# A change to a kernel

A Trainium2 kernel in Tile for eight cores. Each change is traced through the code before it is run; then its result is given, and at the end why.

## The inputs

From the reference program:

~~~python
kernel_name = 'mk_vit_tower_d1_tok_img1024_r4_361add'
~~~

The reference program's inputs, by name, type and shape, before any split over the cores:

~~~text
x: bfloat16 [16, 1, 1024, 256]
L0_tok_W1: bfloat16 [256, 128]
L0_tok_b1: bfloat16 [128]
L0_tok_W2: bfloat16 [128, 1]
L0_tok_b2: bfloat16 [1]
L0_attn_W_k: bfloat16 [256, 256]
L0_attn_W_v: bfloat16 [256, 256]
L0_attn_W_q: bfloat16 [256, 256]
L0_ffn_W1: bfloat16 [8, 1024, 256]
L0_ffn_b1: bfloat16 [8, 1024]
L0_ffn_W2: bfloat16 [8, 256, 1024]
L0_ffn_b2: bfloat16 [8, 256]
~~~

## The kernel

This version passes the check below.

~~~python
import concourse.bass as bass
import concourse.tile as tile
from concourse import mybir
from concourse.libnrt import PhysicalAddress, get_dma_mask_from_physical, logical_to_physical_core_id
from concourse.masks import make_identity
F32 = mybir.dt.float32
BF = mybir.dt.bfloat16
AF = mybir.ActivationFunctionType
OP = mybir.AluOpType
ET = mybir.EngineType
T = 16
D = 256
NH = 16
HW = 1024
def input_shard_spec():
    c = ("core_a", "core_b", "hbm")
    return {
        "x": (None, None, c, None),
        "L0_ffn_W1": (c, None, None),
        "L0_ffn_b1": (c, None),
        "L0_ffn_W2": (c, None, None),
        "L0_ffn_b2": (c, None),
    }
def kernel(tc, ins, outs):
    nc = tc.nc
    x = ins["x"]
    out = outs[0]
    PE, ACT, DVE, POOL = nc.tensor, nc.scalar, nc.vector, nc.gpsimd
    BATCHES = [(0, 3), (3, 6), (6, 9), (9, 11), (11, 12), (12, 13), (13, 14), (14, 15), (15, 16)]
    GROUPS = [(0, 2), (2, 4), (4, 6), (6, 8), (8, 10), (10, 12), (12, 14), (14, 15), (15, 16)]
    from contextlib import ExitStack
    with ExitStack() as es:
        es.enter_context(nc.allow_low_precision(reason="bf16 state and activations"))
        cp = es.enter_context(tc.sbuf_pool(name="const", bufs=1))
        sp = es.enter_context(tc.sbuf_pool(name="state", bufs=2))
        wp = es.enter_context(tc.sbuf_pool(name="work", bufs=2))
        xs = cp.tile([128, T, D], BF, name="xs")
        xv = x[:, 0, :, :].rearrange("t b d -> b t d")
        wn = cp.tile([128, 3, 2, D], BF, name="wn")
        w1 = cp.tile([128, 8, D], BF, name="w1")
        w2 = cp.tile([128, 2, 1024], BF, name="w2")
        b1 = cp.tile([128, 8], BF, name="b1")
        b2 = cp.tile([1, D], BF, name="b2")
        def ldx(eng, i):
            eng.dma_start(out=xs[:, 4 * i:4 * i + 4, :], in_=xv[:, 4 * i:4 * i + 4, :])
        def ldw(eng, i):
            nm = ("L0_attn_W_k", "L0_attn_W_q", "L0_attn_W_v")[i]
            eng.dma_start(out=wn[:, i], in_=ins[nm][:, :].rearrange("(c p) d -> p c d", p=128))
        ident = cp.tile([128, 128], BF, name="ident")
        nident = cp.tile([128, 128], BF, name="nident")
        eps = cp.tile([128, 1], F32, name="eps")
        sel = cp.tile([128, 128], BF, name="sel")
        mhalf = cp.tile([128, 4], F32, name="mhalf")
        scr = cp.tile([128, 1], F32, name="scr")
        wT = cp.tile([128, 2, 3 * D], BF, name="wT")
        xnT = cp.tile([128, 2, T * 128], BF, name="xnT")
        qs = cp.tile([128, T, D], BF, name="qs")
        kn = cp.tile([128, T, D], BF, name="kn")
        mg = cp.tile([128, 3 * D], BF, name="mg")
        mall = cp.tile([128, 8, 3 * D], BF, name="mall")
        ybuf = cp.tile([128, T, D], BF, name="ybuf")
        recv = cp.tile([128, 7, T, D], BF, name="recv")
        hbuf = cp.tile([128, T, D], BF, name="hbuf")
        st = cp.tile([128, T, 6], F32, name="st")
        mv = cp.tile([128, T, 2], F32, name="mv")
        rs = cp.tile([128, T], F32, name="rs")
        ks = cp.tile([128, T, 32], F32, name="ks")
        st2 = cp.tile([128, T, 6], F32, name="st2")
        mv2 = cp.tile([128, T, 2], F32, name="mv2")
        ve2 = cp.tile([128, T], F32, name="ve2")
        rs2 = cp.tile([128, T], F32, name="rs2")
        nb2 = cp.tile([128, T], F32, name="nb2")
        w2T = cp.tile([128, 8, D], BF, name="w2T")
        kb = cp.tile([128, T, D], BF, name="kb")
        kr = cp.tile([128, T, 32], BF, name="kr")
        cs = cp.tile([1, D], F32, name="cs")
        chi = cp.tile([1, D], F32, name="chi")
        clo = cp.tile([1, D], BF, name="clo")
        groups = [list(range(8))]
        es.enter_context(tc.manual_schedule(engines={ET.PE, ET.Activation, ET.DVE, ET.Pool}))
        for i in range(2):
            nc.sync.dma_start(out=xs[:, 2 * i:2 * i + 2, :], in_=xv[:, 2 * i:2 * i + 2, :])
        ldw(nc.scalar, 0)
        ldx(nc.sync, 1)
        ldx(nc.scalar, 2)
        ldw(nc.sync, 2)
        ldx(nc.sync, 3)
        ldw(nc.sync, 1)
        nc.sync.dma_start(out=w2[:], in_=ins["L0_ffn_W2"][0].rearrange("(c p) o -> p c o", p=128))
        nc.sync.dma_start(out=w1[:], in_=ins["L0_ffn_W1"][0].rearrange("(c p) d -> p c d", p=128))
        nc.sync.dma_start(out=b1[:], in_=ins["L0_ffn_b1"][0].rearrange("(c p) -> p c", p=128))
        nc.sync.dma_start(out=b2[:], in_=ins["L0_ffn_b2"][:, :])
        DVE.memset(eps[:], 1e-5)
        ACT.activation(scr[:], eps[:], AF.Sqrt)
        make_identity(nc, ident[:])
        DVE.tensor_scalar(nident[:], ident[:], -1.0, None, OP.mult)
        POOL.memset(sel[:], 0.0)
        POOL.memset(sel[0:2, :], 1.0)
        POOL.memset(mhalf[:], -0.5)
        POOL.memset(mg[:, 2 * D:], 0.0)
        def recipk(b):
            kf = ks[:, 4 * b:4 * b + 4, :].rearrange("p t n -> p (t n)")
            DVE.tensor_scalar(kf, kf, 1e-6, None, OP.add)
            DVE.reciprocal(kr[:, 4 * b:4 * b + 4, :].rearrange("p t n -> p (t n)"), kf)
        def knmul(b):
            DVE.tensor_tensor(
                kn[:, 4 * b:4 * b + 4, :].rearrange("p t (c j n) -> p (t c) j n", c=2, j=8),
                kb[:, 4 * b:4 * b + 4, :].rearrange("p t (c j n) -> p (t c) j n", c=2, j=8),
                kr[:, 4 * b:4 * b + 4, :].rearrange("p t (c n) -> p (t c) n", c=2).unsqueeze(2).broadcast_to([128, 8, 8, NH]),
                OP.mult)
        with tc.psum_pool(name="ps0", bufs=2) as p0:
            def wtrans(m, eng):
                for kc in range(2):
                    pt = p0.tile([128, 2, 2, 128], BF, name="pt")
                    for c in range(2):
                        PE.transpose(pt[:, 0, c, :], wn[:, m, c, kc * 128:(kc + 1) * 128], ident[:])
                    o_ = wT[:, kc, m * D:(m + 1) * D].rearrange("p (c j n) -> p c j n", c=2, j=8)
                    i_ = pt[:, 0].rearrange("p c (n j) -> p c j n", j=8)
                    if eng is ACT:
                        ACT.copy(o_, i_)
                    else:
                        DVE.tensor_copy(o_, i_)
            POOLXN = (3, 5, 7, 9, 11)
            POOLSQ = (1, 2, 3, 4)
            pks = {}
            xns = {}
            sqs = {}
            def d1(u):
                for t in (2 * u, 2 * u + 1):
                    DVE.bn_stats(st[:, t, :], xs[:, t, :])
                for t in (2 * u, 2 * u + 1):
                    DVE.bn_aggr(mv[:, t, :], st[:, t, :])
                ACT.activation(rs[:, 2 * u:2 * u + 2], mv[:, 2 * u:2 * u + 2, 1], AF.Sqrt, bias=eps[:, 0:1])
            def d2(u):
                DVE.reciprocal(rs[:, 2 * u:2 * u + 2], rs[:, 2 * u:2 * u + 2])
                for t in (2 * u, 2 * u + 1):
                    xn = wp.tile([128, D], BF, name="xn", bufs=6)
                    if t in POOLXN:
                        xc = wp.tile([128, D], F32, name="xc")
                        POOL.tensor_tensor(xc[:], xs[:, t, :], mv[:, t, 0:1].broadcast_to([128, D]), OP.subtract)
                        POOL.tensor_tensor(xn[:], xc[:], rs[:, t:t + 1].broadcast_to([128, D]), OP.mult)
                    else:
                        DVE.tensor_scalar(xn[:], xs[:, t, :], mv[:, t, 0:1], rs[:, t:t + 1], OP.subtract, OP.mult)
                    xns[t] = xn
            def x1(u):
                t0 = 2 * u
                pt = p0.tile([128, 2, 2, 128], BF, name="pt")
                for i in range(2):
                    for kc in range(2):
                        PE.transpose(pt[:, i, kc, :], xns[t0 + i][:, kc * 128:(kc + 1) * 128], ident[:])
                ACT.copy(xnT[:, :, t0 * 128:(t0 + 2) * 128].rearrange("p k (i b) -> p i k b", i=2), pt[:])
            def proj(u, m):
                pk = p0.tile([128, 2, D], F32, name="pk", bufs=3)
                for i in range(2):
                    t = 2 * u + i
                    for kc in range(2):
                        PE.matmul(pk[:, i, :], xnT[:, kc, t * 128:(t + 1) * 128], wT[:, kc, m * D:(m + 1) * D], start=kc == 0, stop=kc == 1)
                return pk
            def kcopy(u):
                ACT.copy(kb[:, 2 * u:2 * u + 2, :], pks[u][:])
            def sqr(u):
                sqs[u] = wp.tile([128, 2, D], BF, name="sq", bufs=4)
                kv = kb[:, 2 * u:2 * u + 2, :]
                (POOL if u in POOLSQ else DVE).tensor_tensor(sqs[u][:], kv, kv, OP.mult)
            def knorm(b):
                kp = p0.tile([128, 128], F32, name="kp", bufs=1)
                for i in range(2):
                    sv = sqs[2 * b + i][:].rearrange("p t (c j n) -> p j t c n", c=2, j=8)
                    for j in range(8):
                        PE.matmul(kp[:, i * 64:(i + 1) * 64].rearrange("p (t c n) -> p t c n", t=2, c=2), ident[:], sv[:, j], start=j == 0 and i == 0, stop=j == 7, skip_group_check=True)
                kf = ks[:, 4 * b:4 * b + 4, :].rearrange("p t n -> p (t n)")
                ACT.activation(kf, kp[:], AF.Sqrt)
            def m_trans(u):
                p = p0.tile([128, 2, 2, 128], BF, name="pt")
                for c in range(2):
                    for hc in range(2):
                        PE.transpose(p[:, c, hc, :], w2[:, hc, (2 * u + c) * 128:(2 * u + c + 1) * 128], ident[:])
                DVE.tensor_copy(w2T[:, 2 * u:2 * u + 2, :].rearrange("p c (h o) -> p c h o", h=2), p[:])
            warm = p0.tile([128, 512], F32, name="warm", bufs=1)
            for i in range(24):
                PE.matmul(warm[:, 0:128], ident[:], nident[:], start=True, stop=True, skip_group_check=True)
            d1(0)
            wtrans(0, ACT)
            d1(1)
            for u in range(8):
                d2(u)
                if u + 2 < 8:
                    d1(u + 2)
                x1(u)
                if u >= 1:
                    pks[u - 1] = proj(u - 1, 0)
                if u >= 2:
                    kcopy(u - 2)
                if u >= 3:
                    sqr(u - 3)
                if u == 5:
                    knorm(0)
                    wtrans(2, DVE)
                if u == 7:
                    knorm(1)
            pks[7] = proj(7, 0)
            sqr(5)
            wtrans(1, DVE)
            kcopy(6)
            recipk(0)
            kcopy(7)
            sqr(6)
            knorm(2)
            sqr(7)
            knmul(0)
            m_trans(0)
            knorm(3)
            q0 = proj(0, 1)
            DVE.tensor_copy(qs[:, 0:2, :], q0[:])
            m_trans(1)
            m_trans(2)
            m_trans(3)
        ACT.activation(scr[:], eps[:], AF.Silu)
        p1 = es.enter_context(tc.psum_pool(name="p1", bufs=1))
        S = [None, None]
        Q = {}
        dps = {}
        def bj(ap):
            return ap.rearrange("p (j n) -> p j n", j=8).unsqueeze(2).broadcast_to([128, 8, 8, NH])
        def v4(ap):
            return ap.rearrange("p (j i n) -> p j i n", j=8, i=8)
        def vproj(t):
            for h in range(2):
                d = p1.tile([128, 128], F32, name=f"dps{h}")
                for kc in range(2):
                    PE.matmul(d[:], xnT[:, kc, t * 128:(t + 1) * 128], wT[:, kc, 2 * D + h * 128:2 * D + (h + 1) * 128], start=kc == 0, stop=(kc == 1 and t == 0), skip_group_check=True)
                dps[t, h] = d
        qp = {}
        def qproj(u):
            p = p1.tile([128, 2, D], F32, name="qp")
            for i in range(2):
                t = 2 * u + i
                for kc in range(2):
                    PE.matmul(p[:, i, :], xnT[:, kc, t * 128:(t + 1) * 128], wT[:, kc, D:2 * D], start=kc == 0, stop=kc == 1)
            qp[u] = p
        def qcopy(u):
            ACT.copy(qs[:, 2 * u:2 * u + 2, :], qp[u][:])
        sqp = {}
        sls = {}
        def qred(t, h):
            if h == 0:
                sqp[t] = p1.tile([128, D], F32, name="sqp")
            for j in range(8):
                PE.matmul(sqp[t][:, h * 128:(h + 1) * 128], ident[:], Q[t, h][:, j * 128:(j + 1) * 128], start=(h == 0 and j == 0), stop=j == 7, skip_group_check=True)
        def silu(t):
            sl = wp.tile([128, D], BF, name="sl")
            sc = wp.tile([128, D], BF, name="sc")
            src = sqp[t][:].rearrange("p (c i n) -> p c i n", c=2, i=8)
            ACT.activation(sl[:].rearrange("p (c n i) -> p c i n", c=2, i=8), src, AF.Silu)
            ACT.copy(sc[:].rearrange("p (c n i) -> p c i n", c=2, i=8), src)
            sls[t] = (sl, sc)
        os_ = {}
        def post_o(t):
            os_[t] = wp.tile([128, D], BF, name="o")
            DVE.tensor_tensor(os_[t][:], sls[t][0][:], sls[t][1][:], OP.mult)
        def post_h(t):
            DVE.tensor_tensor(hbuf[:, t, :], os_[t][:], xs[:, t, :], OP.add)
        def post_s(t):
            DVE.bn_stats(st2[:, t, :], hbuf[:, t, :])
        def post_a(t):
            DVE.bn_aggr(mv2[:, t, :], st2[:, t, :])
        def group_of(t):
            for (a, b) in GROUPS:
                if a <= t < b:
                    return a, b
        def post_v(t):
            a, b = group_of(t)
            if t == b - 1:
                DVE.tensor_scalar(ve2[:, a:b], mv2[:, a:b, 1], 1e-5, None, OP.add)
                power(a, b)
        def post_n(t):
            a, b = group_of(t)
            if t == a:
                DVE.scalar_tensor_tensor(nb2[:, a:b], mv2[:, a:b, 0], -1.0, rs2[:, a:b], OP.mult, OP.mult)
        def power(a, b):
            POOL.tensor_tensor(rs2[:, a:b], ve2[:, a:b], mhalf[:, 0:b - a], OP.pow)
        hns = {}
        pts = {}
        hTs = {}
        zs = {}
        def hnorm(t, eng):
            hn = wp.tile([128, D], BF, name="hn")
            if eng is DVE:
                DVE.tensor_scalar(hn[:], hbuf[:, t, :], mv2[:, t, 0:1], rs2[:, t:t + 1], OP.subtract, OP.mult)
            else:
                ACT.activation(hn[:], hbuf[:, t, :], AF.Identity, bias=nb2[:, t:t + 1], scale=rs2[:, t:t + 1])
            hns[t] = hn
        def htrans(t):
            pt = p1.tile([128, 4, 2, 128], BF, name="pt")
            for kc in range(2):
                PE.transpose(pt[:, 0, kc, :], hns[t][:, kc * 128:(kc + 1) * 128], ident[:])
            pts[t] = pt
        def hcopy(t):
            hT = wp.tile([128, 2, 128], BF, name="hT")
            ACT.copy(hT[:], pts[t][:, 0])
            hTs[t] = hT
        def zmm(t):
            g = t // 2
            z = p1.tile([128, 512], F32, name="z")[:, 0:D]
            PE.matmul(z, ident[:], hbuf[:, t, :], start=True, stop=False)
            PE.matmul(z, sel[:], mall[:, g, 2 * D:], start=False, stop=False)
            for kc in range(2):
                PE.matmul(z, hTs[t][:, kc, :], mall[:, g, kc * D:(kc + 1) * D], start=False, stop=kc == 1)
            zs[t] = z
        def ycopy(t):
            ACT.copy(ybuf[:, t, :], zs[t])
        P = {}
        U = {}
        dd = {}
        A = {}
        def mulP(t, h):
            P[h] = wp.tile([128, HW], BF, name=f"P{h}", bufs=1)
            for c in range(2):
                r = slice(c * 512, (c + 1) * 512)
                k = kn[:, t, h * 128 + c * 64:h * 128 + (c + 1) * 64].rearrange("p (j n) -> p j n", j=4).unsqueeze(2).broadcast_to([128, 4, 8, NH])
                DVE.tensor_tensor(P[h][:, r].rearrange("p (j i n) -> p j i n", j=4, i=8), S[h][:, r].rearrange("p (j i n) -> p j i n", j=4, i=8), k, OP.mult)
        def red(t, h):
            for j in range(8):
                PE.matmul(dps[t, h][:], nident[:], P[h][:, j * 128:(j + 1) * 128], start=False, stop=j == 7, skip_group_check=True)
        def delta(t, h):
            dd[h] = wp.tile([128, 128], BF, name=f"d{h}")
            ACT.copy(dd[h][:], dps[t, h][:])
        def mulU(t, h):
            U[h] = wp.tile([128, HW], BF, name=f"U{h}")
            DVE.tensor_tensor(
                v4(U[h][:]), dd[h][:].rearrange("p (i n) -> p i n", i=8).unsqueeze(1).broadcast_to([128, 8, 8, NH]),
                bj(kn[:, t, h * 128:(h + 1) * 128]), OP.mult)
        def addS():
            for c in range(2):
                A[0, c] = p1.tile([128, 512], F32, name=f"A{c}")
                PE.matmul(A[0, c][:], ident[:], S[0][:, c * 512:(c + 1) * 512], start=True, stop=False)
        def addU():
            for c in range(2):
                PE.matmul(A[0, c][:], ident[:], U[0][:, c * 512:(c + 1) * 512], start=False, stop=True)
        def addV():
            A[1] = wp.tile([128, HW], BF, name="A1")
            DVE.tensor_tensor(A[1][:], S[1][:], U[1][:], OP.add)
        def tanh(t, h):
            Sn = sp.tile([128, HW], BF, name=f"S{h}", bufs=3)
            if t == 0:
                ACT.activation(Sn[:], U[h][:], AF.Tanh)
            elif h == 0:
                for c in range(2):
                    ACT.activation(Sn[:, c * 512:(c + 1) * 512], A[0, c][:], AF.Tanh)
            else:
                for c in range(2):
                    ACT.activation(Sn[:, c * 512:(c + 1) * 512], A[1][:, c * 512:(c + 1) * 512], AF.Tanh)
            S[h] = Ss[t, h] = Sn
        Ss = {}
        def mulQ(t, h, eng):
            Q[t, h] = wp.tile([128, HW], BF, name=f"Q{h}", bufs=3)
            eng.tensor_tensor(v4(Q[t, h][:]), v4(Ss[t, h][:]), bj(qs[:, t, h * 128:(h + 1) * 128]), OP.mult)
        def m_mm(hc):
            p = p1.tile([128, 512], F32, name=f"A{hc}")
            for c in range(8):
                PE.matmul(p[:, 0:D], w1[:, c, hc * 128:(hc + 1) * 128], w2T[:, c, :], start=c == 0, stop=c == 7)
            ACT.copy(mg[:, hc * D:(hc + 1) * D], p[:, 0:D])
        pb = {}
        def m_bias():
            pb[0] = p1.tile([128, 512], F32, name="z")
            for c in range(8):
                PE.matmul(pb[0][0:1, 0:D], b1[:, c:c + 1], w2T[:, c, :], start=c == 0, stop=c == 7)
        def m_bias2():
            DVE.tensor_tensor(cs[:], pb[0][0:1, 0:D], b2[:], OP.add)
            DVE.tensor_copy(mg[0:1, 2 * D:], cs[:])
            DVE.tensor_copy(chi[:], mg[0:1, 2 * D:])
            DVE.tensor_tensor(clo[:], cs[:], chi[:], OP.subtract)
            nc.sync.dma_start(out=mg[1:2, 2 * D:], in_=clo[:])
        with tc.collective(replica_groups=groups, shared_outs=[mall[:], recv[:]], sems=1 + len(BATCHES)) as cc:
            def m_send():
                cc.remote_dma_broadcast_einops(mall[:], mg[:], remote_sem=cc.sems[0], repeat="R p f -> S p R f")
                cc.wait_inc(cc.sems[0], 16, acquire=[mall[:]])
            def send(bi):
                t0, t1 = BATCHES[bi]
                sem = cc.sems[1 + bi]
                for arm in tc.SwitchCoreId([ET.Pool, ET.SP], n=256):
                    rank = arm.logical % 8
                    node = arm.node_id_4
                    base = arm.logical - rank
                    phys = [logical_to_physical_core_id(base + r, node) for r in range(8)]
                    if rank != 0:
                        dst = PhysicalAddress.from_phys(phys[0])
                        cc.remote_dma(
                            recv[:, rank - 1, t0:t1, :], ybuf[:, t0:t1, :], remote_sem=sem,
                            pid=dst.pnc, routing_id=dst.rid,
                            dma_engine_mask=get_dma_mask_from_physical(phys[rank], phys[0]))
                    else:
                        inc = sum(bin(get_dma_mask_from_physical(phys[r], phys[0])).count("1") for r in range(1, 8))
                        cc.wait_inc(sem, inc, acquire=[recv[:, :, t0:t1, :]])
                        ov = out[t0:t1].rearrange("t b d -> b t d")
                        nc.sync.dma_start(out=ov[0:128], in_=ybuf[:, t0:t1, :])
                        for t in range(t0, t1):
                            nc.sync.dma_start(out=out[t, 128:].rearrange("(r p) d -> p r d", p=128), in_=recv[:, :, t, :])
            done = [0]
            QDVE = (9,)
            def do_y(u):
                ycopy(u)
                if u == BATCHES[done[0]][1] - 1:
                    send(done[0])
                    done[0] += 1
            vproj(0)
            for t in range(T):
                last = t == T - 1
                hn_t, hc_t, y_t = t - 5, t - 6, t - 6
                if t > 0:
                    mulP(t, 0)
                    red(t, 0)
                if t >= 3:
                    post_a(t - 3)
                if hn_t >= 0:
                    post_n(hn_t)
                if hc_t >= 0:
                    htrans(hc_t)
                if t > 0:
                    mulP(t, 1)
                    red(t, 1)
                    addS()
                if t >= 3:
                    post_v(t - 3)
                if t >= 2:
                    silu(t - 2)
                delta(t, 0)
                if hc_t >= 0:
                    hcopy(hc_t)
                if hn_t >= 0:
                    hnorm(hn_t, ACT)
                if 1 <= t <= 7:
                    qcopy(t)
                delta(t, 1)
                if y_t >= 1:
                    do_y(y_t - 1)
                if t >= 2:
                    post_o(t - 2)
                mulU(t, 0)
                if t >= 2:
                    post_h(t - 2)
                mulU(t, 1)
                if t > 0:
                    addU()
                    addV()
                if t - 1 in QDVE:
                    mulQ(t - 1, 1, DVE)
                if t >= 2:
                    post_s(t - 2)
                if t in (0, 2, 4):
                    recipk(t // 2 + 1)
                if t in (1, 3, 5):
                    knmul(t // 2 + 1)
                tanh(t, 0)
                tanh(t, 1)
                if t == 0:
                    m_mm(0)
                    m_mm(1)
                    m_bias()
                if t == 1:
                    m_bias2()
                mulQ(t, 0, DVE if last else POOL)
                if t not in QDVE:
                    mulQ(t, 1, DVE if last else POOL)
                if hc_t >= 0:
                    zmm(hc_t)
                if t + 1 < T:
                    vproj(t + 1)
                if t <= 6:
                    qproj(t + 1)
                if t == 1:
                    m_send()
                if t >= 1:
                    qred(t - 1, 0)
                    qred(t - 1, 1)
            htrans(10)
            post_a(13)
            post_v(13)
            hnorm(11, DVE)
            silu(14)
            do_y(9)
            hcopy(10)
            zmm(10)
            htrans(11)
            post_o(14)
            post_h(14)
            qred(15, 0)
            qred(15, 1)
            post_s(14)
            do_y(10)
            hcopy(11)
            zmm(11)
            post_a(14)
            silu(15)
            post_v(14)
            hnorm(12, DVE)
            htrans(12)
            post_o(15)
            post_h(15)
            hnorm(13, DVE)
            post_s(15)
            hcopy(12)
            do_y(11)
            post_a(15)
            zmm(12)
            post_v(15)
            htrans(13)
            hnorm(14, DVE)
            hcopy(13)
            do_y(12)
            zmm(13)
            htrans(14)
            hnorm(15, DVE)
            hcopy(14)
            do_y(13)
            zmm(14)
            htrans(15)
            hcopy(15)
            do_y(14)
            zmm(15)
            do_y(15)
~~~

## The check

Each version is built for the chip and then run in the instruction-level simulator with its race detector on. The run must end, and the outputs must be finite and agree with the reference within bounds. A version can fail by a data race, a semaphore race, a deadlock, NaN or inf, wrong values, a read of memory that it has not written, or a refusal by the build. The simulator fills memory that was never written with NaN and refuses most reads of bytes that still belong to an earlier tile. Tile gives a tile its slot at its first write; tiles of one tag take their slots in the order in which the code first writes them, while other ready work may be reordered; a deadlock over slots is found when the kernel is built. The race detector takes semaphore waits and drains, with what follows from them, as order. Queue order serves between TensorE's matmuls and transposes, except in the row-tile case below; on another engine it does not order a compute instruction's write after an earlier compute instruction's read, whatever the distance. It also counts as data races, when nothing orders them, two engines on one PSUM bank and 32-partition quadrant, reads included; two matmuls from different row tiles of one tiling mode into one bank and quadrant; and two Pool instructions in which different Q7 cores both read or both write the same 16 partitions, the cores being counted from each operand's start partition. A wait on an engine's compute instruction covers its earlier compute instructions. Most reads of SBUF or PSUM bytes last written under another tensor's name are refused, padding included.

## Change 1, to the kernel above

~~~diff
--- before.py
+++ after.py
@@ -54,11 +54,17 @@
         scr = cp.tile([128, 1], F32, name="scr")
         wT = cp.tile([128, 2, 3 * D], BF, name="wT")
         xnT = cp.tile([128, 2, T * 128], BF, name="xnT")
+        cdiag = cp.tile([128, 128], BF, name="cdiag")
+        coff = cp.tile([128, 128], BF, name="coff")
+        dg = cp.tile([128, T, 128], BF, name="dg")
+        sd = cp.tile([128, T], F32, name="sd")
+        wr = cp.tile([128, 2, 3 * D], BF, name="wr")
         qs = cp.tile([128, T, D], BF, name="qs")
         kn = cp.tile([128, T, D], BF, name="kn")
         mg = cp.tile([128, 3 * D], BF, name="mg")
         mall = cp.tile([128, 8, 3 * D], BF, name="mall")
         ybuf = cp.tile([128, T, D], BF, name="ybuf")
+        xT = ybuf[:].rearrange("p t d -> p (t d)").rearrange("p (k b) -> p k b", k=2)
         recv = cp.tile([128, 7, T, D], BF, name="recv")
         hbuf = cp.tile([128, T, D], BF, name="hbuf")
         st = cp.tile([128, T, 6], F32, name="st")
@@ -73,16 +79,14 @@
         w2T = cp.tile([128, 8, D], BF, name="w2T")
         kb = cp.tile([128, T, D], BF, name="kb")
         kr = cp.tile([128, T, 32], BF, name="kr")
-        cs = cp.tile([1, D], F32, name="cs")
-        chi = cp.tile([1, D], F32, name="chi")
         clo = cp.tile([1, D], BF, name="clo")
         groups = [list(range(8))]
         es.enter_context(tc.manual_schedule(engines={ET.PE, ET.Activation, ET.DVE, ET.Pool}))
         for i in range(2):
             nc.sync.dma_start(out=xs[:, 2 * i:2 * i + 2, :], in_=xv[:, 2 * i:2 * i + 2, :])
         ldw(nc.scalar, 0)
-        ldx(nc.sync, 1)
-        ldx(nc.scalar, 2)
+        ldx(nc.scalar, 1)
+        ldx(nc.sync, 2)
         ldw(nc.sync, 2)
         ldx(nc.sync, 3)
         ldw(nc.sync, 1)
@@ -94,13 +98,15 @@
         ACT.activation(scr[:], eps[:], AF.Sqrt)
         make_identity(nc, ident[:])
         DVE.tensor_scalar(nident[:], ident[:], -1.0, None, OP.mult)
+        POOL.memset(coff[:], -1.0 / D)
+        DVE.tensor_tensor(cdiag[:], ident[:], coff[:], OP.add)
         POOL.memset(sel[:], 0.0)
         POOL.memset(sel[0:2, :], 1.0)
         POOL.memset(mhalf[:], -0.5)
         POOL.memset(mg[:, 2 * D:], 0.0)
         def recipk(b):
             kf = ks[:, 4 * b:4 * b + 4, :].rearrange("p t n -> p (t n)")
-            DVE.tensor_scalar(kf, kf, 1e-6, None, OP.add)
+            DVE.scalar_tensor_tensor(ks[:, 4 * b:4 * b + 4, :], sd[:, 4 * b:4 * b + 4].unsqueeze(2).broadcast_to([128, 4, 32]), 1e-6, ks[:, 4 * b:4 * b + 4, :], OP.mult, OP.add)
             DVE.reciprocal(kr[:, 4 * b:4 * b + 4, :].rearrange("p t n -> p (t n)"), kf)
         def knmul(b):
             DVE.tensor_tensor(
@@ -108,113 +114,173 @@
                 kb[:, 4 * b:4 * b + 4, :].rearrange("p t (c j n) -> p (t c) j n", c=2, j=8),
                 kr[:, 4 * b:4 * b + 4, :].rearrange("p t (c n) -> p (t c) n", c=2).unsqueeze(2).broadcast_to([128, 8, 8, NH]),
                 OP.mult)
+        def diag(t, eng):
+            if eng is POOL:
+                POOL.tensor_tensor(dg[:, t, :], ident[:], rs[:, t:t + 1].broadcast_to([128, 128]), OP.mult)
+            else:
+                DVE.tensor_scalar(dg[:, t, :], ident[:], rs[:, t:t + 1], None, OP.mult)
+        def strans(u, pt):
+            for i in range(2):
+                t = 2 * u + i
+                for kc in range(2):
+                    PE.matmul(pt[:, i, kc, :], xs[:, t, kc * 128:(kc + 1) * 128], dg[:, t, :], start=(i == 0 and kc == 0), stop=True, skip_group_check=True)
+        def scopy(u, pt, eng):
+            o_ = xnT[:, :, 2 * u * 128:(2 * u + 2) * 128].rearrange("p k (i b) -> p i k b", i=2)
+            (ACT.copy if eng is ACT else DVE.tensor_copy)(o_, pt)
         with tc.psum_pool(name="ps0", bufs=2) as p0:
-            def wtrans(m, eng):
+            POOLSQ = (0, 1, 3, 4, 6)
+            ACTSQ = (2, 5)
+            pks = {}
+            sqs = {}
+            wps = {}
+            def wtr(m):
+                wps[m] = p0.tile([128, 2, 2, 128], BF, name="pt", bufs=3)
                 for kc in range(2):
-                    pt = p0.tile([128, 2, 2, 128], BF, name="pt")
                     for c in range(2):
-                        PE.transpose(pt[:, 0, c, :], wn[:, m, c, kc * 128:(kc + 1) * 128], ident[:])
-                    o_ = wT[:, kc, m * D:(m + 1) * D].rearrange("p (c j n) -> p c j n", c=2, j=8)
-                    i_ = pt[:, 0].rearrange("p c (n j) -> p c j n", j=8)
-                    if eng is ACT:
-                        ACT.copy(o_, i_)
-                    else:
-                        DVE.tensor_copy(o_, i_)
-            POOLXN = (3, 5, 7, 9, 11)
-            POOLSQ = (1, 2, 3, 4)
-            pks = {}
-            xns = {}
-            sqs = {}
-            def d1(u):
+                        PE.transpose(wps[m][:, kc, c, :], wn[:, m, c, kc * 128:(kc + 1) * 128], ident[:])
+            def wcp(m, kc, eng):
+                o_ = wr[:, kc, m * D:(m + 1) * D].rearrange("p (c j n) -> p c j n", c=2, j=8)
+                i_ = wps[m][:, kc].rearrange("p c (n j) -> p c j n", j=8)
+                (ACT.copy if eng is ACT else DVE.tensor_copy)(o_, i_)
+            def wcen(m):
+                p = p0.tile([128, 2, D], F32, name="pk", bufs=4)
+                for kc in range(2):
+                    for k2 in range(2):
+                        PE.matmul(p[:, kc, :], (cdiag if k2 == kc else coff)[:], wr[:, k2, m * D:(m + 1) * D], start=k2 == 0, stop=k2 == 1)
+                ACT.copy(wT[:, :, m * D:(m + 1) * D], p[:])
+            def stats(u):
                 for t in (2 * u, 2 * u + 1):
                     DVE.bn_stats(st[:, t, :], xs[:, t, :])
+            def aggr(u):
                 for t in (2 * u, 2 * u + 1):
                     DVE.bn_aggr(mv[:, t, :], st[:, t, :])
-                ACT.activation(rs[:, 2 * u:2 * u + 2], mv[:, 2 * u:2 * u + 2, 1], AF.Sqrt, bias=eps[:, 0:1])
-            def d2(u):
-                DVE.reciprocal(rs[:, 2 * u:2 * u + 2], rs[:, 2 * u:2 * u + 2])
-                for t in (2 * u, 2 * u + 1):
-                    xn = wp.tile([128, D], BF, name="xn", bufs=6)
-                    if t in POOLXN:
-                        xc = wp.tile([128, D], F32, name="xc")
-                        POOL.tensor_tensor(xc[:], xs[:, t, :], mv[:, t, 0:1].broadcast_to([128, D]), OP.subtract)
-                        POOL.tensor_tensor(xn[:], xc[:], rs[:, t:t + 1].broadcast_to([128, D]), OP.mult)
-                    else:
-                        DVE.tensor_scalar(xn[:], xs[:, t, :], mv[:, t, 0:1], rs[:, t:t + 1], OP.subtract, OP.mult)
-                    xns[t] = xn
-            def x1(u):
-                t0 = 2 * u
-                pt = p0.tile([128, 2, 2, 128], BF, name="pt")
+            def stdv(b):
+                ACT.activation(sd[:, 4 * b:4 * b + 4], mv[:, 4 * b:4 * b + 4, 1], AF.Sqrt, bias=eps[:, 0:1])
+            pts0 = {}
+            def xtr(u):
+                pts0[u] = p0.tile([128, 2, 2, 128], BF, name="pt", bufs=3)
                 for i in range(2):
                     for kc in range(2):
-                        PE.transpose(pt[:, i, kc, :], xns[t0 + i][:, kc * 128:(kc + 1) * 128], ident[:])
-                ACT.copy(xnT[:, :, t0 * 128:(t0 + 2) * 128].rearrange("p k (i b) -> p i k b", i=2), pt[:])
-            def proj(u, m):
-                pk = p0.tile([128, 2, D], F32, name="pk", bufs=3)
+                        PE.transpose(pts0[u][:, i, kc, :], xs[:, 2 * u + i, kc * 128:(kc + 1) * 128], ident[:])
+            def xcp(u, eng):
+                o_ = xT[:, :, 2 * u * 128:(2 * u + 2) * 128].rearrange("p k (i b) -> p i k b", i=2)
+                (ACT.copy if eng is ACT else DVE.tensor_copy)(o_, pts0[u][:])
+            def kproj(u):
+                pk = p0.tile([128, 2, D], F32, name="pk", bufs=4)
                 for i in range(2):
                     t = 2 * u + i
                     for kc in range(2):
-                        PE.matmul(pk[:, i, :], xnT[:, kc, t * 128:(t + 1) * 128], wT[:, kc, m * D:(m + 1) * D], start=kc == 0, stop=kc == 1)
-                return pk
+                        PE.matmul(pk[:, i, :], xT[:, kc, t * 128:(t + 1) * 128], wT[:, kc, 0:D], start=kc == 0, stop=kc == 1)
+                pks[u] = pk
             def kcopy(u):
                 ACT.copy(kb[:, 2 * u:2 * u + 2, :], pks[u][:])
-            def sqr(u):
                 sqs[u] = wp.tile([128, 2, D], BF, name="sq", bufs=4)
                 kv = kb[:, 2 * u:2 * u + 2, :]
-                (POOL if u in POOLSQ else DVE).tensor_tensor(sqs[u][:], kv, kv, OP.mult)
-            def knorm(b):
+                if u in ACTSQ:
+                    ACT.activation(sqs[u][:], pks[u][:], AF.Square)
+                else:
+                    (POOL if u in POOLSQ else DVE).tensor_tensor(sqs[u][:], kv, kv, OP.mult)
+            kps = {}
+            def kred(b):
                 kp = p0.tile([128, 128], F32, name="kp", bufs=1)
                 for i in range(2):
                     sv = sqs[2 * b + i][:].rearrange("p t (c j n) -> p j t c n", c=2, j=8)
                     for j in range(8):
                         PE.matmul(kp[:, i * 64:(i + 1) * 64].rearrange("p (t c n) -> p t c n", t=2, c=2), ident[:], sv[:, j], start=j == 0 and i == 0, stop=j == 7, skip_group_check=True)
-                kf = ks[:, 4 * b:4 * b + 4, :].rearrange("p t n -> p (t n)")
-                ACT.activation(kf, kp[:], AF.Sqrt)
-            def m_trans(u):
-                p = p0.tile([128, 2, 2, 128], BF, name="pt")
-                for c in range(2):
-                    for hc in range(2):
-                        PE.transpose(p[:, c, hc, :], w2[:, hc, (2 * u + c) * 128:(2 * u + c + 1) * 128], ident[:])
-                DVE.tensor_copy(w2T[:, 2 * u:2 * u + 2, :].rearrange("p c (h o) -> p c h o", h=2), p[:])
-            warm = p0.tile([128, 512], F32, name="warm", bufs=1)
-            for i in range(24):
-                PE.matmul(warm[:, 0:128], ident[:], nident[:], start=True, stop=True, skip_group_check=True)
-            d1(0)
-            wtrans(0, ACT)
-            d1(1)
-            for u in range(8):
-                d2(u)
-                if u + 2 < 8:
-                    d1(u + 2)
-                x1(u)
-                if u >= 1:
-                    pks[u - 1] = proj(u - 1, 0)
-                if u >= 2:
-                    kcopy(u - 2)
-                if u >= 3:
-                    sqr(u - 3)
-                if u == 5:
-                    knorm(0)
-                    wtrans(2, DVE)
-                if u == 7:
-                    knorm(1)
-            pks[7] = proj(7, 0)
-            sqr(5)
-            wtrans(1, DVE)
+                kps[b] = kp
+            def ksqrt(b):
+                ACT.activation(ks[:, 4 * b:4 * b + 4, :].rearrange("p t n -> p (t n)"), kps[b][:], AF.Sqrt)
+            warm = p0.tile([128, 512], F32, name="kp", bufs=1)
+            def fill(n):
+                for i in range(n):
+                    PE.matmul(warm[:, 0:128], ident[:], nident[:], start=True, stop=True, skip_group_check=True)
+            fill(14)
+            xtr(0)
+            stats(0)
+            xcp(0, DVE)
+            wtr(0)
+            wcp(0, 0, ACT)
+            wcp(0, 1, DVE)
+            xtr(1)
+            fill(2)
+            xcp(1, DVE)
+            wcen(0)
+            aggr(0)
+            stats(1)
+            xtr(2)
+            kproj(0)
+            kcopy(0)
+            xcp(2, DVE)
+            aggr(1)
+            xtr(3)
+            kproj(1)
+            kcopy(1)
+            xcp(3, DVE)
+            stdv(0)
+            stats(2)
+            xtr(4)
+            kproj(2)
+            kcopy(2)
+            xcp(4, DVE)
+            wtr(2)
+            stats(3)
+            xtr(5)
+            kproj(3)
+            kcopy(3)
+            wcp(2, 0, ACT)
+            wcp(2, 1, ACT)
+            xcp(5, DVE)
+            aggr(2)
+            aggr(3)
+            xtr(6)
+            kproj(4)
+            kcopy(4)
+            stdv(1)
+            wcen(2)
+            xcp(6, DVE)
+            stats(4)
+            xtr(7)
+            kproj(5)
+            kcopy(5)
+            kred(0)
+            wtr(1)
+            xcp(7, DVE)
+            stats(5)
+            ksqrt(0)
+            kproj(6)
             kcopy(6)
+            aggr(4)
+            aggr(5)
+            kproj(7)
+            kcopy(7)
+            kred(1)
+            ksqrt(1)
+            stdv(2)
+            stats(6)
+            stats(7)
+            aggr(6)
+            aggr(7)
+            wcp(1, 0, ACT)
+            wcp(1, 1, ACT)
+            kred(2)
+            ksqrt(2)
+            wcen(1)
+            kred(3)
+            ksqrt(3)
+            stdv(3)
             recipk(0)
-            kcopy(7)
-            sqr(6)
-            knorm(2)
-            sqr(7)
+            DVE.reciprocal(rs[:, 0:8], sd[:, 0:8])
+            diag(0, DVE)
+            diag(1, DVE)
+            pt = p0.tile([128, 2, D], F32, name="pk", bufs=4)[:].rearrange("p i (k b) -> p i k b", k=2)
+            strans(0, pt)
+            scopy(0, pt, DVE)
             knmul(0)
-            m_trans(0)
-            knorm(3)
-            q0 = proj(0, 1)
-            DVE.tensor_copy(qs[:, 0:2, :], q0[:])
-            m_trans(1)
-            m_trans(2)
-            m_trans(3)
+            for t in range(2, 8):
+                diag(t, POOL)
+            DVE.reciprocal(rs[:, 8:16], sd[:, 8:16])
+            for t in range(8, 12):
+                diag(t, POOL)
         ACT.activation(scr[:], eps[:], AF.Silu)
         p1 = es.enter_context(tc.psum_pool(name="p1", bufs=1))
         S = [None, None]
@@ -355,21 +421,33 @@
         def mulQ(t, h, eng):
             Q[t, h] = wp.tile([128, HW], BF, name=f"Q{h}", bufs=3)
             eng.tensor_tensor(v4(Q[t, h][:]), v4(Ss[t, h][:]), bj(qs[:, t, h * 128:(h + 1) * 128]), OP.mult)
-        def m_mm(hc):
-            p = p1.tile([128, 512], F32, name=f"A{hc}")
+        mp = {}
+        def m_trans(u):
+            p = p1.tile([128, 512], BF, name="z")[:].rearrange("p (c h i) -> p c h i", c=2, h=2)
+            for c in range(2):
+                for hc in range(2):
+                    PE.transpose(p[:, c, hc, :], w2[:, hc, (2 * u + c) * 128:(2 * u + c + 1) * 128], ident[:])
+            mp[u] = p
+        def m_tcopy(u):
+            ACT.copy(w2T[:, 2 * u:2 * u + 2, :].rearrange("p c (h o) -> p c h o", h=2), mp[u])
+        def m_mm(hc, half):
+            if half == 0:
+                mp["m"] = p1.tile([128, 512], F32, name="z")
+            for c in range(4 * half, 4 * half + 4):
+                PE.matmul(mp["m"][:, 0:D], w1[:, c, hc * 128:(hc + 1) * 128], w2T[:, c, :], start=c == 0, stop=c == 7)
+        def m_copy(hc):
+            ACT.copy(mg[:, hc * D:(hc + 1) * D], mp["m"][:, 0:D])
+        def m_bias():
+            mp["b"] = p1.tile([128, 512], F32, name="z")
             for c in range(8):
-                PE.matmul(p[:, 0:D], w1[:, c, hc * 128:(hc + 1) * 128], w2T[:, c, :], start=c == 0, stop=c == 7)
-            ACT.copy(mg[:, hc * D:(hc + 1) * D], p[:, 0:D])
-        pb = {}
-        def m_bias():
-            pb[0] = p1.tile([128, 512], F32, name="z")
-            for c in range(8):
-                PE.matmul(pb[0][0:1, 0:D], b1[:, c:c + 1], w2T[:, c, :], start=c == 0, stop=c == 7)
-        def m_bias2():
-            DVE.tensor_tensor(cs[:], pb[0][0:1, 0:D], b2[:], OP.add)
-            DVE.tensor_copy(mg[0:1, 2 * D:], cs[:])
-            DVE.tensor_copy(chi[:], mg[0:1, 2 * D:])
-            DVE.tensor_tensor(clo[:], cs[:], chi[:], OP.subtract)
+                PE.matmul(mp["b"][0:1, 0:D], b1[:, c:c + 1], w2T[:, c, :], start=c == 0, stop=False)
+            PE.matmul(mp["b"][0:1, 0:D], ident[0:1, 0:1], b2[:], start=False, stop=True)
+        def m_bhi():
+            ACT.copy(mg[0:1, 2 * D:], mp["b"][0:1, 0:D])
+        def m_blo():
+            PE.matmul(mp["b"][0:1, 0:D], nident[0:1, 0:1], mg[0:1, 2 * D:], start=False, stop=True, skip_group_check=True)
+        def m_blc():
+            ACT.copy(clo[:], mp["b"][0:1, 0:D])
             nc.sync.dma_start(out=mg[1:2, 2 * D:], in_=clo[:])
         with tc.collective(replica_groups=groups, shared_outs=[mall[:], recv[:]], sems=1 + len(BATCHES)) as cc:
             def m_send():
@@ -403,7 +481,29 @@
                 if u == BATCHES[done[0]][1] - 1:
                     send(done[0])
                     done[0] += 1
+            def m_all(f, *a):
+                return lambda: f(*a)
+            def pair(u):
+                p = p1.tile([128, 2, D], F32, name="qp")[:].rearrange("p i (k b) -> p i k b", k=2)
+                strans(u, p)
+                scopy(u, p, ACT)
+            EARLY_ACT = {
+                1: [m_all(m_tcopy, 1), m_all(m_trans, 2), m_all(m_tcopy, 2)],
+                2: [m_all(m_tcopy, 3)],
+                3: [m_all(m_copy, 0)],
+                4: [m_all(m_copy, 1)],
+                5: [m_all(m_bhi), m_all(m_blo), m_all(m_blc)],
+            }
+            EARLY_PE = {
+                0: [m_all(m_trans, 0), m_all(m_tcopy, 0), m_all(m_trans, 1)],
+                1: [m_all(m_trans, 3)],
+                2: [m_all(m_mm, 0, 0), m_all(m_mm, 0, 1)],
+                3: [m_all(m_mm, 1, 0), m_all(m_mm, 1, 1)],
+                4: [m_all(m_bias)],
+            }
             vproj(0)
+            qproj(0)
+            qcopy(0)
             for t in range(T):
                 last = t == T - 1
                 hn_t, hc_t, y_t = t - 5, t - 6, t - 6
@@ -431,6 +531,9 @@
                     hnorm(hn_t, ACT)
                 if 1 <= t <= 7:
                     qcopy(t)
+                if t in EARLY_ACT:
+                    for f in EARLY_ACT[t]:
+                        f()
                 delta(t, 1)
                 if y_t >= 1:
                     do_y(y_t - 1)
@@ -453,12 +556,13 @@
                     knmul(t // 2 + 1)
                 tanh(t, 0)
                 tanh(t, 1)
-                if t == 0:
-                    m_mm(0)
-                    m_mm(1)
-                    m_bias()
+                if t <= 6:
+                    pair(t + 1)
+                for f in EARLY_PE.get(t, ()):
+                    f()
                 if t == 1:
-                    m_bias2()
+                    for t_ in range(12, 16):
+                        diag(t_, POOL)
                 mulQ(t, 0, DVE if last else POOL)
                 if t not in QDVE:
                     mulQ(t, 1, DVE if last else POOL)
@@ -468,7 +572,7 @@
                     vproj(t + 1)
                 if t <= 6:
                     qproj(t + 1)
-                if t == 1:
+                if t == 5:
                     m_send()
                 if t >= 1:
                     qred(t - 1, 0)
~~~

### Trace

1. Hunks in order.
- New SBUF tiles `cdiag`, `coff`, `dg`, `sd`, `wr`; `xT` becomes a [128, 2, 2048] view of `ybuf`. `cs` and `chi` go.
- Two x loads swap queues.
- `coff` and `cdiag` are built; `recipk` uses `sd`.
- `diag`, `strans`, `scopy` are added.
- The p0 phase is rewritten: tags `pt` 3, `pk` 4, `kp` 1 (shared with `warm`), `sq` 4.
- `m_trans`, `m_mm` and `m_bias` move into p1 tag `z`; the bias is added on TensorE.
- Loop: `pair` in tag `qp`, the EARLY tables, diags 12–15 at t=1, `m_send` at t=5.

2. Is there SBUF space? Bytes per partition, constants:
- xs 8192, wn 3072, w1 and w2 8192, b1 32, b2 512, ident/nident/sel 768, eps/mhalf/scr 96, wT 3072, xnT 8192: 32128.
- cdiag/coff 512, dg 4096, sd 64, wr 3072: 39872.
- qs/kn 16384, mg 1536, mall 12288, ybuf 8192, recv 57344, hbuf 8192: 143808.
- st 384, mv 128, rs 64, ks 2048, the second statistics 704, w2T 4096, kb 8192, kr 1024, clo 512: 160960.
- Work: sq 4096, sl/sc/o/hn/hT 5120, P 4096, d 1024, U 8192, A1 4096, Q 12288: 38912. State S: 12288.

The total is 212160. The Trainium skill's SBUF page gives about 208 KiB usable, about 212,800 bytes, so about 650 remain. The old total, with cs/chi 2048, xn 3072 and xc 2048 but without the 7744 new bytes, is 211584. It fits by this sum, tightly; allocations hidden in the builder are not shown.

3. PSUM banks. p0: 3+4+1 = 8. p1 tags: dps0, dps1, qp, sqp, pt, z, A0, A1 = 8. Both fit.

4. Is the algebra right? `cdiag` = I − 1/256 and `coff` = −1/256; 255/256 needs eight significant bits, so bf16 holds both exactly. `wcen` makes wT = C·W, so x·wT = (x−mean)W. For K, the factor 1/sd is omitted: k/(‖k‖ + 1e-6·sd) equals the old ratio, and `recipk` computes `sd*1e-6 + ks`. For q and v, `strans` computes xs.T @ diag(rs) with `rs` = 1/sd. Values agree up to bf16 rounding.

5. Written before read? `stdv(0)` reads mv 0..3 after aggr 0, 1; `stdv(1)` after aggr 2, 3; `stdv(2)` after 4, 5; `stdv(3)` after 6, 7. rs 0:8 follows stdv 0 and 1; rs 8:16 follows stdv 2 and 3. dg 0, 1 come from DVE, 2..11 from Pool, 12..15 at t=1. `pair(t+1)` first needs dg 12 at t=5 and dg 15 at t=6. `vproj(2)` at t=1 reads xnT of pair 1, issued at t=0. `vproj(15)` at t=14 reads pair 7, issued at t=6. All are covered.

6. Accumulation bits in `strans`: only (i=0, kc=0) has start. By the PSUM page, that clears the whole 2 KiB bank's bits in the written quadrants, so the three later blocks, on disjoint columns, overwrite. In `wcen`, start for kc=1 clears the bits of a finished half, not its data. Correct.

7. Slots of `sq`: can four buffers deadlock? `kcopy(4)` has Pool write sqs[4], needing sqs[0] released by `kred(0)`, which is issued later, after `kproj(5)`. ACT's Square for sqs[5] also waits for `kred(0)`. TensorE before that: `kproj(4)`, `wcen(2)`, `xtr(7)`, `kproj(5)`. `wcen(2)` needs wr from ACT's `wcp(2)`, earlier than the Square. `kproj(5)` takes the slot of pks[2], freed by `kcopy(2)`, and xT from DVE's `xcp(5)`. `xtr(7)` takes wps[2]'s slot, copied already. `kred(0)` needs sqs[0] and sqs[1], earlier on Pool. No cycle while each engine keeps its own order.

Next: sqs[6] (Pool) and sqs[7] (DVE) need `kred(1)`. Before it TensorE runs `wtr(1)`, `kproj(6)`, `kproj(7)`. These need `xcp(5)`, `xcp(6)`, `xcp(7)`, and pks 3 and 4 copied, all ahead of the blocked writes. `kred(1)` needs `kp` released by `ksqrt(0)`, which ACT reaches once `kred(0)` is done. Again there is no ring.

8. Remaining p0 slots. `pt` runs x0, w0, x1, x2, x3, x4, w2, x5, x6, x7, w1; each reuse finds its predecessor's copy already issued. `pk` runs wcen0, k0..k4, wcen2, k5..k7, wcen1, strans, likewise. `warm`'s last matmul precedes the first `kp`.

9. `xT` in `ybuf`: `xcp` writes, `kproj` reads, and the first `ycopy` is at t=7. All go through one tensor, so Tile's access history orders the overwrite.

10. Tag `qp`: qproj(0), qcopy(0), pair(1) with its ACT copy, qproj(1), qcopy(1) at t=1, pair(2). The last is qproj(7) at t=6 and qcopy(7) at t=7. Writers and readers alternate.

11. Tag `z`: trans/tcopy 0..3 through t=2; m_mm(0) at t=2, copy at t=3; m_mm(1) at t=3, copy at t=4; bias at t=4, read at t=5; `zmm(0)` at t=6. At t=1 ACT holds `m_tcopy(2)` for TensorE's `m_trans(2)`, which sits behind `red` and `addS`; neither needs ACT's later `delta(1,1)`. `mp["m"]` is rebound only after `m_copy(0)`. w2T is complete before m_mm at t=2.

12. Bias: after `m_bias`, `mp["b"]` holds b1·W2 + b2. `m_bhi` stores bf16; `m_blo` adds −hi with start=False on set bits, leaving the residue; `clo` goes to row 1 by DMA. Does the K=1 matmul following K=128 ones count as a conflict across row tiles? The check names different row tiles of one tiling mode; a 128-row and a 32-row tile are different modes, and both start at row 0. `m_blo` follows ACT's read by a Tile dependency. Some doubt stays, without a rule against it.

13. `m_send` at t=5 follows every write of mg, and the first reader of `mall` is `zmm(0)` at t=6. Its semaphore and wait count of 16 are untouched.

14. Operand legality: Pool's `diag` uses SBUF only, all from partition 0. The new two-input DVE op starts both inputs at 0. PSUM writes by TensorE are fp32, or bf16 transposes of even unit-step runs.

15. Weighing: no certain fault is met. The riskiest access is the early reuse of `sq` slots, closed by the order traced in step 7. The margin of about 650 bytes and the K=1 accumulation carry the residual risk. The forecast is a pass.

Verdict before the run: it passes the check (chance of passing: 77 in 100).

### Result

The version passed the check.

## Why change 1 passed

A near version read memory that it had not written, or went out of bounds:

~~~text
concourse.bass_interp.WorkerFailure: Worker process crashed during simulation: 1 (exit code 1), 2 (exit code 1), 3 (exit code 1), 4 (exit code 1), 5 (exit code 1), 6 (exit code 1), 7 (exit code 1), 8 (exit code 1)
Worker 1 raised RuntimeError: Attempt to read data for sbuf tensor mall_125 (id: 28) accessed memory that's uninitialized
(The other workers' errors are in this exception's `raised`, and on stderr.)
~~~

From that version to this one:

~~~diff
--- before.py
+++ after.py
@@ -489,18 +489,16 @@
                 scopy(u, p, ACT)
             EARLY_ACT = {
-                1: [m_all(m_tcopy, 1)],
-                2: [m_all(m_tcopy, 2)],
-                3: [m_all(m_tcopy, 3)],
-                4: [m_all(m_copy, 0)],
-                5: [m_all(m_copy, 1)],
-                6: [m_all(m_bhi), m_all(m_blo), m_all(m_blc)],
+                1: [m_all(m_tcopy, 1), m_all(m_trans, 2), m_all(m_tcopy, 2)],
+                2: [m_all(m_tcopy, 3)],
+                3: [m_all(m_copy, 0)],
+                4: [m_all(m_copy, 1)],
+                5: [m_all(m_bhi), m_all(m_blo), m_all(m_blc)],
             }
             EARLY_PE = {
                 0: [m_all(m_trans, 0), m_all(m_tcopy, 0), m_all(m_trans, 1)],
-                1: [m_all(m_trans, 2)],
-                2: [m_all(m_trans, 3)],
-                3: [m_all(m_mm, 0, 0), m_all(m_mm, 0, 1)],
-                4: [m_all(m_mm, 1, 0), m_all(m_mm, 1, 1)],
-                5: [m_all(m_bias)],
+                1: [m_all(m_trans, 3)],
+                2: [m_all(m_mm, 0, 0), m_all(m_mm, 0, 1)],
+                3: [m_all(m_mm, 1, 0), m_all(m_mm, 1, 1)],
+                4: [m_all(m_bias)],
             }
             vproj(0)
@@ -575,5 +573,5 @@
                 if t <= 6:
                     qproj(t + 1)
-                if t == 6:
+                if t == 5:
                     m_send()
                 if t >= 1:
~~~

The easiest place to break is the first read of `mall`. `zmm(hc_t)` first runs at t=6, with hc_t=0, and reads `mall[:, 0, ...]`. `cc.wait_inc(cc.sems[0], 16, acquire=[mall[:]])` executes nothing by itself: it makes this core's later reads and writes of `mall` wait for the count, not earlier ones. That is a settled fact of the tool, and it decides the case. So `m_send()` must come before that `zmm` in code order. Here `if t == 5:` puts it one trip earlier.

The near version had `if t == 6:`, and in the loop body that line stands below `zmm(hc_t)`. `zmm(0)` was therefore emitted before the declaration, with nothing making it wait. Its run stopped on "sbuf tensor mall_125 ... accessed memory that's uninitialized", which names the buffer; that `zmm(0)` was the reader follows from the code.

Moving the send alone (not run) would have cut off the bias row, since `m_bhi` and `m_blc` stood at trip 6. So `m_trans(2)` moves forward within trip 1, and from `m_tcopy(2)` on the EARLY entries move one trip up: `m_bias` to 4, and the bias copies to 5. They run in the first half of trip 5, before `m_send`, so `mg` is fully written, `clo` included, when it is sent.

The trace in hindsight. The forecast was right. Step 13 decided it: "`m_send` at t=5 follows every write of mg, and the first reader of `mall` is `zmm(0)` at t=6." Step 15 nevertheless ranked `sq` slots as the riskiest access.

Step 14 is false in "The new two-input DVE op": two are added, the `cdiag` add and the `scalar_tensor_tensor` in `recipk`; the inputs of both start at partition 0. Step 1 is false where it has `m_bias` move into p1 tag `z`: the old `m_bias` already used that tag, and only `m_trans` and `m_mm` move there. The space total of 212160, the bank counts and the slot order recount correctly.

Step 12 rested on an inference about tiling modes, and step 2 left builder allocations open. The pass settles that the build found space and that the detector reported nothing on the K=1 matmul; it does not settle the K=1 case for the chip.

To carry over. When a change moves a collective send whose wait binds later reads, not earlier ones, compare its line with the first reader of the received buffer inside the same loop trip, and with the last write of the source.
